# A change to a kernel

A Trainium2 kernel in raw Bass. Each change is traced through the code before it is run; then its result is given, and at the end why.

## The inputs

From the reference program:

~~~python
kernel_name = 'mk_gps_d1_gnn_r8_2c2545'
~~~

The reference program's inputs, by name, type and shape:

~~~text
x: float32 [6250, 256]
src: int32 [106250]
dst: int32 [106250]
L0_gnn_W0_0: float32 [256, 512]
L0_gnn_b0_0: float32 [512]
L0_gnn_W1_0: float32 [256, 512]
L0_gnn_b1_0: float32 [512]
L0_gnn_W0_1: float32 [512, 256]
L0_gnn_b0_1: float32 [256]
L0_gnn_W1_1: float32 [512, 256]
L0_gnn_b1_1: float32 [256]
L0_mix_Wq: float32 [256, 256]
L0_mix_bq: float32 [256]
L0_mix_Wk: float32 [256, 256]
L0_mix_bk: float32 [256]
L0_mix_Wv: float32 [256, 256]
L0_mix_bv: float32 [256]
L0_mix_Wfc: float32 [256, 256]
L0_mix_bfc: float32 [256]
L0_ffn_Wg: float32 [256, 8]
L0_ffn_bg: float32 [8]
L0_ffn_bias: float32 [8]
L0_ffn_W1: float32 [8, 256, 512]
L0_ffn_b1: float32 [8, 512]
L0_ffn_W2: float32 [8, 512, 256]
L0_ffn_b2: float32 [8, 256]
~~~

## The kernel

This version passes the check below. Parts that the changes do not touch are left out, as marked.

~~~python
import concourse.bass as bass
from concourse import mybir
from contextlib import ExitStack
F32, F16, I32 = mybir.dt.float32, mybir.dt.float16, mybir.dt.int32
U32, BF16 = mybir.dt.uint32, mybir.dt.bfloat16
ALU, ACT, AX = mybir.AluOpType, mybir.ActivationFunctionType, mybir.AxisListType
RADD = bass.bass_isa.ReduceOp.add
P = 128
N, D, F, EXPERTS, HEADS = 6250, 256, 512, 8, 8
EDGES = 106250
T = -(-N // P)
LAST = N - (T - 1) * P
# ... lines 13 to 20 left out
RB = 10
DA, DB, DJ = 8, 16, 13
ABLK = T + 1
STORE = ((0, 5), (5, 9), (9, 13))
TC = T + 3
QB = 4
Q = TC // QB
LEAD = 3
S = 2048.0
W = 7
HALF = ((0, 4), (4, 3))
OVROW = T * P
BLK = 256
NBLK = (2 * N + EXPERTS * (BLK - 1)) // BLK
REG = -(-(N + BLK) // BLK) * BLK
SPARE_ROW = EXPERTS * REG
ROWS = SPARE_ROW + BLK
GATE = 9
ROWW = 2 * D + 2 * GATE
CNT = 300
EPS = 1e-5
def gps_layer(nc, io):
    ctx = ExitStack()
    with ctx:
        ctx.enter_context(nc.allow_non_contiguous_dma(reason="bias columns"))
        def sb(name, shape, dt=F32):
            return ctx.enter_context(nc.sbuf_tensor(name, shape, dt))
        def sem(name):
            return ctx.enter_context(nc.semaphore(name))
        feat_dram = nc.dram_tensor("feat_dram", [(T + 1) * P, 2 * D], F16).ap()
        sum_dram = nc.dram_tensor("sum_dram", [(T + 2) * P, 2 * D], F32).ap()
        a_dram = nc.dram_tensor("a_dram", [T, P, ABLK * P], F16).ap()
        ends_dram = nc.dram_tensor("ends_dram", [2, P, E], I32).ap()
        w_dram = nc.dram_tensor("w_dram", [EXPERTS, P, 8 * F], F16).ap()
        rows_dram = nc.dram_tensor("rows_dram", [ROWS, ROWW // 2], F32).ap()
        xT_dram = nc.dram_tensor("xT_dram", [T * P, D], F32).ap()
        RW = sb("RW", [P, 2 * 8 * F + T * 2 * D], F16)
# ... lines 58 to 60 left out
        R3h = R3[:, :].bitcast(F16)
        class Words:
            def __init__(self):
                self.at = 0
            def i32(self, n):
                self.at += n
                assert self.at <= T * D, self.at
                return R3i[:, self.at - n:self.at]
            def f32(self, n):
                self.at += n
                assert self.at <= T * D, self.at
                return R3[:, self.at - n:self.at]
            def f16(self, n):
                n = -(-n // 2)
                self.at += n
                assert self.at <= T * D, self.at
                return R3h[:, 2 * (self.at - n):2 * self.at]
# ... lines 78 to 83 left out
        key1 = wr.f16(T * CAP)
        key2, ends = (wr.f16(T * CAP * 2).rearrange("p (c k) -> p c k", k=2) for _ in range(2))
# ... lines 86 to 88 left out
        same = wr.f16(PACK * CAP * CAP)
        ahead = wr.f16(PACK * CAP * CAP)
        wr.at = at_pairs
        below = wr.f16(T * NS)
        sampI = wr.i32(NS)
        sampF = wr.f16(NS)
        cntS = wr.f16(U)
        cntF = wr.f32(T)
        wr.at = at_pairs
        cover = wr.f16(T * TC)
        wr.at = 0
        digitI = wr.i32((T + 1) * TC)
        TT = sb("TT", [P, (T + 1) * TC], F16)
        TU = sb("TU", [P, (T + 1) * TC], F16)
        iotaR = sb("iotaR", [P, P], F16)
        iotaU = sb("iotaU", [P, U], F16)
        tiles = sb("tiles", [P, T])
        back = sb("back", [P, T])
        half = sb("half", [P, 1])
        earlier = sb("earlier", [P, CAP * CAP], F16)
        flip = sb("flip", [P, P], F16)
# ... lines 110 to 114 left out
        digitA = sb("digitA", [P, DA], F16)
        digitB = sb("digitB", [P, DB], F16)
        samej = sb("samej", [P, DJ * DB], F16)
        stepA = sb("stepA", [P, DA], F16)
        sameb = sb("sameb", [P, DB], F16)
# ... lines 120 to 122 left out
        stepT = sb("stepT", [P, DA], F16)
        iotaB = sb("iotaB", [P, P], F16)
        keys = [sb(f"keys{i}", [P, TC, 2], F16) for i in range(2)]
        ident16 = sb("ident16", [P, P], F16)
        ident = sb("ident", [P, P])
        zeros16 = sb("zeros16", [P, P], F16)
        neg4 = sb("neg4", [P, 4, P], F16)
        ones = sb("ones", [P, P])
# ... lines 131 to 135 left out
        bhs = sb("bhs", [P, 4])
        zb = sb("zb", [P, D])
        Ms = sb("Ms", [P, 2, D])
        degF = sb("degF", [P, T])
        rd1 = sb("rd1", [P, T])
        rd2 = sb("rd2", [P, T])
        sums = sb("sums", [P, 4])
        iota8 = sb("iota8", [P, 8])
        zeros32 = sb("zeros32", [P, ROWW // 2])
        toks = sb("toks", [P, T])
        turns = sb("turns", [P, NBLK])
        cred = sb("cred", [P, 2])
        iscA = sb("iscA", [P, EXPERTS])
        csA = sb("csA", [P, EXPERTS])
        b1A = sb("b1A", [P, EXPERTS * 4])
# ... lines 151 to 156 stand in the diff
        smalli = small[:, :].bitcast(I32)
        vals = small[:, 16:19]
        hsc, csc = small[:, 48:49], small[:, 49:50]
        unsc, ysc = small[:, 54:55], small[:, 55:56]
        sbh = small[:, 60:64]
        BIG = 17330
        big = sb("big", [P, BIG])
        bigh = big[:, :].bitcast(F16)
        bigi = big[:, :].bitcast(I32)
        def BB(q):
            return q % 4 if q < 12 else 4
        def blocks(q):
            return QB if q < Q - 1 else 2
        def Y4(i):
            return 4 + (i % 3 if i < 6 else 3)
        banks = [ctx.enter_context(nc.psum_tensor(f"bank{i}", [P, 512], F32)) for i in range(8)]
        bank0h = banks[0][:, :].bitcast(F16)
        class Space:
            def __init__(self, at=0):
                self.at = at
            def f32(self, *shape):
# ... lines 178 to 182 left out
                assert self.at <= BIG, self.at
                return ap
            def f16(self, *shape):
                n = 1
                for s in shape:
                    n *= s
                ap = bigh[:, 2 * self.at:2 * self.at + n]
                self.at += -(-n // 2)
                assert self.at <= BIG, self.at
                return ap
            def i32(self, *shape):
# ... lines 194 to 198 left out
                assert self.at <= BIG, self.at
                return ap
        sp1 = Space()
        OH = [sp1.f16(CAP * U) for _ in range(2)]
        at_L = sp1.at
        V = [sp1.f16(CAP * 2 * U) for _ in range(3)]
        R1 = [sp1.f16(CAP * P) for _ in range(2)]
        at_T = at_L + 4 * 2 * D
        sqs = big[:, at_T:at_T + 1024]
        base = [sp1.f16(U) for _ in range(2)]
        prod = sp1.f16(CAP * U)
        held = sp1.f32(CAP)
        rank2 = sp1.f16(CAP * 2).rearrange("p (c k) -> p c k", k=2)
        A12 = sp1.f16(2 * T * U).rearrange("p (k n) -> p k n", k=2)
# ... lines 213 to 221 left out
        assert sp2.at <= at_T
# ... lines 223 to 229 left out
        OT = [sp3b.f16(P * QB).rearrange("p (b m) -> p b m", b=QB) for _ in range(Q)]
        OU = [sp3b.f16(P * QB).rearrange("p (b m) -> p b m", b=QB) for _ in range(Q)]
        at_ab = 2 * sp3b.at
        Ab = [sp3b.f16(QB * P) for _ in range(Q)]
# ... lines 234 to 241 left out
        xrow = [sp3b.f16(ROWW) for _ in range(2)]
        xtg = sp3b.f16(2 * D)
        pick = [sp3b.f32(2 * 8).rearrange("p (k n) -> p k n", k=2) for _ in range(2)]
        oneh = [sp3b.f16(8) for _ in range(2)]
        seen = sp3b.f16(8)
# ... lines 247 to 256 left out
        gpart = sp3b.f16(2 * 24).bitcast(BF16).rearrange("p (k g n) -> p k g n", k=2, g=3)
        spo = Space(sp3b.at)
        oX = spo.f16(2 * D)
        oA = spo.f32(2 * D)
        oN = spo.f32(2 * D)
        oSel = spo.f16(P)
# ... lines 263 to 269 left out
        oHt, oHl = spd.f16(U), spd.f16(P)
        degT = spd.f32(P)
        spa = Space(spo.at)
        TTb = spa.f16((T + 1) * TC)
        oneA, oneB = spa.f16(TC * DA), spa.f16(TC * DB)
        keyb = spa.f16(TC * 2).rearrange("p (c k) -> p c k", k=2)
        assert spa.at <= spo.at + EXPERTS * D
        spz = Space(first_row)
        Z, Y = spz.f16(14 * DB), spz.f16(P)
        assert spz.at <= first_row + 2 * D
        sp4 = Space()
        hhi4, hlo4 = (sp4.f16(4 * W * P).rearrange("p (f n) -> p f n", f=4) for _ in range(2))
        h4 = [sp4.f32(4 * P) for _ in range(4)]
        WcP = [sp4.f16(4 * 2 * D).rearrange("p (f n) -> p f n", f=4) for _ in range(2)]
        xT4 = [sp4.f32(W * D) for _ in range(2)]
        ylo = sp4.f32(D)
        wraw = sp4.f32(4 * F)
        wsq = sp4.f32(2 * F)
        wout = sp4.f16(8 * F)
        braw = sp4.f32(4)
        sq3, nr3, nv3 = sp4.f32(3), sp4.f32(3), sp4.f32(3)
        ex3, cl3 = sp4.i32(3), sp4.f32(3)
# ... lines 292 to 301 stand in the diff
        yg = [sp5.f32(2 * D).rearrange("p (j n) -> p j n", j=2) for _ in range(2)]
        gates = sp5.f32(NBLK * 2 * GATE)
        wt = [sp5.f32(2) for _ in range(2)]
        to = [sp5.i32(2) for _ in range(2)]
        sp6 = Space()
        nbf, endf, dltf = (sp6.f32(8) for _ in range(3))
        cnti, nbi = sp6.i32(8), sp6.i32(8)
        tri8 = sp6.f32(8 * 8).rearrange("p (a b) -> p a b", a=8)
        past = sp6.f32(NBLK * 8).rearrange("p (b e) -> p b e", e=8)
        jump = sp6.f32(NBLK * 8).rearrange("p (b e) -> p b e", e=8)
        expf, rowf, row2, need, alike = (sp6.f32(NBLK) for _ in range(5))
        assert sp5.at <= first_row and sp6.at <= first_row, (sp5.at, sp6.at, first_row)
        TOP = BIG - (4 * NBLK + 8 + 8 + 8 * 8 + NBLK + 8 * 5 + 24 + 8 + 2 * P // 2 + 16)
        spt = Space(TOP)
        rowI, expI, padI, needI, clearI = spt.i32(NBLK), spt.i32(NBLK), spt.i32(8), spt.i32(NBLK), spt.i32(NBLK)
# ... lines 317 to 322 left out
        iotab = spt.f32(NBLK)
        base8 = spt.f32(8)
        lower, ones16 = spt.f16(P), spt.f16(P)
        assert spt.at <= BIG
        for s in (sp3b, spo, sp5, sp6):
            assert s.at <= TOP, (s.at, TOP)
        for s in (sp1, sp4):
            assert s.at <= lasting, (s.at, lasting)
        assert spo.at + EXPERTS * D <= TOP, (spo.at, TOP)
        bankh = [b[:, :].bitcast(F16) for b in banks]
        def w1(e, part, k, f):
            return RW[:, bass.ds(e * (8 * F) + (part * 2 * F + k * F + f * P), P)]
# ... lines 335 to 404 left out
        s_hr = sem("s_hr")
        s_hl = sem("s_hl")
        s_yp = sem("s_yp")
        s_yh = sem("s_yh")
        s_zc = sem("s_zc")
        s_yl = sem("s_yl")
# ... lines 411 to 425 left out
        s_l2 = sem("s_l2")
        s_lp = sem("s_lp")
        s_lr = sem("s_lr")
        s_we = sem("s_we")
        s_wg = sem("s_wg")
        s_gv = sem("s_gv")
        s_gp = sem("s_gp")
        s_lv = sem("s_lv")
        s_le = sem("s_le")
        s_g2 = sem("s_g2")
        s_oneh = sem("s_oneh")
        s_prefix = sem("s_prefix")
        s_slot2 = sem("s_slot2")
        s_cr = sem("s_cr")
        s_sx = [sem(f"s_sx{i}") for i in range(2)]
        s_tab = sem("s_tab")
        s_pad = sem("s_pad")
        s_b2 = sem("s_b2")
        s_xb = [sem(f"s_xb{i}") for i in range(2)]
        s_tx = sem("s_tx")
        s_xc = sem("s_xc")
        s_up = sem("s_up")
        s_ua = sem("s_ua")
        s_us = sem("s_us")
        s_dp = sem("s_dp")
        s_da = sem("s_da")
        s_yg = sem("s_yg")
        s_sum = [sem(f"s_sum{i}") for i in range(2)]
        s_x2 = sem("s_x2")
        block = ctx.enter_context(nc.Block())
        @block.sync
        def _(sp):
            sp.wait_ge(s_start, 1)
            zrows = zeros32[:, :].rearrange("p (a c) -> p a c", a=1).to_broadcast([P, 2, ROWW // 2])
            v = io["dst"][0:(P - 1) * E].rearrange("(p c) -> p c", c=E)
            sp.dma_start(eD[0:112, 0:E], v[0:112, :]).then_inc(s_edges, 16)
            sp.dma_start(eD[112:127, 0:E], v[112:127, :]).then_inc(s_edges, 16)
            sp.dma_start(eD[127:128, 0:LASTE],
                         io["dst"][(P - 1) * E:EDGES].rearrange("(a n) -> a n", a=1)).then_inc(s_edges, 16)
            sp.dma_start(xin[0], io["x"][0:P, :]).then_inc(s_x[0], 16)
            sp.dma_start(xin[1], io["x"][P:2 * P, :]).then_inc(s_x[1], 16)
            def stretch(t):
# ... lines 468 to 470 left out
                r = sp.value_load(winI[0:1, t:t + 1], min_val=0, max_val=EDGES - WIN)
# ... lines 472 to 506 left out
            sp.dma_start(rows_dram[SPARE_ROW:ROWS, :].rearrange("(p j) c -> p j c", j=2), zrows).then_inc(s_pad, 16)
            with sp.Fori(0, T) as t:
# ... lines 509 to 513 left out
            def load4(g, par):
                rows4 = xT_dram[g * (W * P):(g + 1) * (W * P), :] if isinstance(g, int) else \
                    xT_dram[bass.ds(g * (W * P), W * P), :]
                sp.dma_start(xT4[par].rearrange("p (t c) -> p t c", t=W),
# ... lines 518 to 523 left out
            with sp.Fori(1, T // W // 2) as k:
                for par in range(2):
                    sp.wait_ge(s_yp, k * (2 * W) + par * W)
                    load4(2 * k + par, par)
            sp.wait_ge(s_yp, T - W)
            load4(T // W - 1, 0)
            sp.wait_ge(s_yp, W + T)
            sp.wait_ge(s_wst, 16 * EXPERTS)
            sp.wait_ge(s_yl, 1 + T)
# ... lines 533 to 535 left out
            def load_a(t, par, free=None):
                if free is not None:
                    sp.wait_ge(s_ap[1], free)
                for h, (n0, n1) in enumerate(((0, 6 * QB * P), (6 * QB * P, ABLK * P))):
                    rows_a = a_dram[t, :, n0:n1] if isinstance(t, int) else \
# ... lines 541 to 555 left out
            with sp.Fori(0, T // 2 - 1) as k:
                for i in range(2):
                    t = 2 * k + i + 1
                    load_a(t + 1, i, t)
                    rows_x(t)
            load_a(T - 1, 0, T - 2)
            rows_x(T - 2)
            sp.wait_ge(s_xrf, T)
            sp.dma_start(xres[0:LAST, :], io["x"][(T - 1) * P:N, :]).then_inc(s_xr, 16)
            sp.dma_start(io["out"][(T - 2) * P:(T - 1) * P, :], R3[:, (T - 2) * D:(T - 1) * D]).then_inc(s_x2, 16)
            sp.wait_ge(s_xrf, T + 1)
            sp.dma_start(io["out"][(T - 1) * P:N, :], R3[0:LAST, (T - 1) * D:T * D]).then_inc(s_x2, 16)
            sp.wait_ge(s_tab, 1)
            for e in range(EXPERTS):
                r = sp.value_load(padI[0:1, e:e + 1], min_val=0, max_val=SPARE_ROW - BLK)
                sp.dma_start(rows_dram[bass.ds(r, BLK), :].rearrange("(p j) c -> p j c", j=2), zrows)\
                  .then_inc(s_pad, 16)
# ... lines 573 to 591 stand in the diff
            allow = dict(allow_small_or_imprecise_dtypes=True)
            nc.gpsimd.iota(zrow[:, :], [[0, 1]], base=OVROW, channel_multiplier=1, **allow)
            nc.gpsimd.iota(iotaR[:, :], [[1, P]], base=0, channel_multiplier=0, **allow)
            nc.gpsimd.iota(iotaU[:, :], [[1, U]], base=0, channel_multiplier=0, **allow)
            nc.gpsimd.iota(turns[:, :], [[32, NBLK // 2], [32, 2]], base=0, channel_multiplier=0, **allow)
            nc.gpsimd.iota(toks[:, :], [[-P, T]], base=N, channel_multiplier=-1, **allow)
            nc.gpsimd.iota(tiles[:, :], [[1, T]], base=0, channel_multiplier=0, **allow)
            nc.gpsimd.iota(back[:, :], [[-1, T]], base=T, channel_multiplier=0, **allow)
            nc.gpsimd.iota(digitA[:, :], [[DB, DA]], base=0, channel_multiplier=0, **allow)
            nc.gpsimd.iota(digitB[:, :], [[1, DB]], base=0, channel_multiplier=0, **allow)
            nc.gpsimd.iota(lane[:, :], [[0, 1]], base=0, channel_multiplier=1)
            nc.gpsimd.memset(samej[:, :], 1.0)
            nc.gpsimd.memset(ones16, 1.0)
            nc.gpsimd.memset(earlier[:, :], 1.0)
            nc.gpsimd.memset(flip[:, :], 0.0)
# ... lines 607 to 627 left out
            nc.gpsimd.memset(ident16[:, :], 0.0)
            nc.gpsimd.memset(ones[:, :], 1.0)
# ... lines 630 to 633 left out
            nc.gpsimd.iota(iotab, [[1, NBLK]], base=0, channel_multiplier=0, **allow)
# ... lines 635 to 638 left out
            for m in (ident, ident16):
# ... lines 640 to 653 left out
            def wait(s, n):
                pool.drain()
                pool.wait_ge(s, n)
                nc.gpsimd.tensor_tensor(pwait[:, 0:1], ones[:, 0:1], ones[:, 0:1], ALU.add)
            def overflow(L):
                if L == 0:
# ... lines 660 to 666 left out
                    wait(s_ends, 96)
                pool.dma_start(feat_dram[0:T * P, :].rearrange("(t p) c -> p t c", p=P),
                               R2[:, :].rearrange("p (t c) -> p t c", t=T)).then_inc(s_of[L], 16)
                pool.dma_start(feat_dram[T * P:(T + 1) * P, :], zeros32[:, 0:D].bitcast(F16)).then_inc(s_of[L], 16)
# ... lines 671 to 674 left out
                wait(s_of[L], 64)
                with pool.Fori(0, E) as c:
                    for i in range(2):
# ... lines 678 to 680 left out
                        wait(s_oi[L], m * 16 + 16)
                        wait(s_oj[L], m * 16 + 16)
# ... lines 683 to 686 left out
                        wait(s_o5v[L], m + 1)
                        pool.indirect_dma_start(out=sum_dram, out_offset=bass.IndirectOffsetOnAxis(ap=ow, axis=0),
                                                in_=oN, in_offset=None).then_inc(s_os[L], 16)
                        wait(s_os[L], m * 16 + 16)
                with pool.Fori(0, T) as t:
                    pool.dma_start(oA, sum_dram[bass.ds(t * P, P), :]).then_inc(s_ol[L], 16)
                    wait(s_o6[L], t + 1)
            lacking = pool.value_load(flag[0:1, 0:1])
# ... lines 695 to 700 left out
            def expert(e, first):
                if not first:
                    wait(s_wst, e * 16)
# ... lines 704 to 712 left out
                wait(s_wq, e + 1)
                nc.gpsimd.partition_all_reduce(nr3, sq3, P, RADD).then_inc(s_wr, 1)
                wait(s_wh, e + 1)
                wait(s_wo, e + 1)
# ... lines 717 to 719 left out
            with pool.Fori(1, EXPERTS) as e:
                expert(e, False)
            pool.wait_ge(s_yl, 1 + T)
# ... lines 723 to 728 left out
                pool.dma_start(RW[:, e * 8 * F:(e + 1) * 8 * F], w_dram[e, :, :]).then_inc(s_we, 16)
            pool.wait_ge(s_yp, W + T)
            for e in range(2):
                weights(e)
            def scatter(t, par, rows=P):
                wait(s_slot2, t + 1)
                for k in range(2):
                    pool.indirect_dma_start(
                        out=rows_dram, out_offset=bass.IndirectOffsetOnAxis(ap=slot2[par][0:rows, k:k + 1], axis=0),
                        in_=xrow[par].bitcast(F32)[0:rows, :], in_offset=None).then_inc(s_sx[par], 16)
            with pool.Fori(0, T // 2) as k:
                scatter(2 * k, 0)
                scatter(2 * k + 1, 1)
            scatter(T - 1, 0, LAST)
            pool.wait_ge(s_ap[1], T)
# ... lines 744 to 767 stand in the diff
        def _(dve):
            v = nc.vector
            v.memset(eD[:, LASTE:E], OVROW).then_inc(s_start, 1)
            v.memset(small[:, 2:3], 0.0).then_inc(s_xtc, 1)
            v.memset(small[:, 13:14], 0.0).then_inc(s_st[0], 16)
            v.memset(small[:, 14:15], 0.0).then_inc(s_st[1], 16)
            v.memset(small[:, 46:47], 0.0).then_inc(s_st[2], 16)
            v.memset(small[:, 3:4], 0.0).then_inc(s_ac, 1)
            v.memset(small[:, 4:5], 0.0).then_inc(s_an[0], 1)
            v.memset(small[:, 5:6], 0.0).then_inc(s_an[1], 1)
            v.memset(small[:, 6:7], 0.0).then_inc(s_zc, 3)
            v.memset(small[:, 7:8], 0.0).then_inc(s_xrf, 1)
            v.memset(small[:, 8:9], 0.0).then_inc(s_da, 2)
            v.memset(small[:, 9:10], 0.0).then_inc(s_us, 4)
            v.memset(small[:, 59:60], 0.0).then_inc(s_cr, 1)
# ... lines 783 to 797 left out
            v.tensor_scalar(half[:, :], zrow[:, :], float(OVROW + P // 2), None, ALU.is_ge)
# ... lines 799 to 822 left out
            def prepare(g):
# ... lines 824 to 841 left out
                v.scalar_tensor_tensor(out=tile(movF), in0=tile(ownF), scalar=half[:, 0:1],
# ... lines 843 to 1026 left out
            def digits(t):
                v.tensor_scalar(keyb, deep(TTb[:, bass.ds(t * TC, TC)], [P, TC, 2]), 1.0, None, ALU.mult)
                dve.drain()
                if not isinstance(t, int):
# ... lines 1031 to 1118 left out
            def filed2(t, par):
                head = xrow[par].bitcast(F32)[:, D:D + GATE]
# ... lines 1121 to 1134 left out
            def tables():
                dve.wait_ge(s_prefix, T + 1)
                v.tensor_scalar(cnti, banks[6][:, CNT:CNT + 8], float(BLK - 1), None, ALU.add)
# ... lines 1138 to 1144 left out
                v.tensor_scalar(dltf, nbf, -float(BLK), float(REG), ALU.mult, ALU.add)
# ... lines 1146 to 1148 left out
                v.tensor_tensor(past, deep(iotab, [P, NBLK, 8]), wide(endf, [P, NBLK, 8]), ALU.is_ge)
                dve.drain()
                v.tensor_tensor(jump, past, wide(dltf, [P, NBLK, 8]), ALU.mult)
# ... lines 1152 to 1154 left out
                v.tensor_scalar(need, expf, 2.0, 1.0, ALU.min, ALU.add)
                v.memset(alike[:, 0:1], 0.0)
                v.tensor_tensor(alike[:, 1:NBLK], expf[:, 1:NBLK], expf[:, 0:NBLK - 1], ALU.is_equal)
                v.tensor_scalar(expI, expf, float(EXPERTS - 1), None, ALU.min)
                dve.drain()
                v.scalar_tensor_tensor(out=row2, in0=iotab, scalar=float(BLK), in1=rowf, op0=ALU.mult, op1=ALU.add)
                dve.drain()
                v.scalar_tensor_tensor(out=clearI, in0=alike, scalar=-32.0, in1=turns[:, :], op0=ALU.mult, op1=ALU.add)
                v.tensor_scalar(needI, need, 16.0, None, ALU.mult)
                v.tensor_scalar(rowI, row2, float(SPARE_ROW), None, ALU.min)
                dve.drain()
                v.memset(small[:, 59:60], 0.0).then_inc(s_tab, 1)
            def overflow(L, rd):
                with dve.Fori(0, E) as c:
# ... lines 1169 to 1210 left out
                with dve.Fori(0, T) as t:
# ... lines 1212 to 1221 left out
            lacking = dve.value_load(flag[0:1, 0:1])
# ... lines 1223 to 1243 left out
            with dve.Fori(1, T) as t:
# ... lines 1245 to 1248 left out
            def tile4(n, i):
# ... lines 1250 to 1253 left out
                dve.wait_ge(s_yl, n + 1)
                v.scalar_tensor_tensor(out=ylo, in0=bank[:, 0:D], scalar=ysc, in1=R2[:, bass.ds(n * 2 * D, D)],
                                       op0=ALU.mult, op1=ALU.subtract).then_inc(s_zc, 1)
            def low4(g):
                for h, (t0, tn) in enumerate(HALF):
                    for f in range(4):
                        dve.wait_ge(s_hr, g * 8 + 4 * h + f + 5)
# ... lines 1261 to 1297 left out
            with dve.Fori(0, T // W) as g:
                low4(g)
                for i in range(W):
                    tile4(g * W + i, i)
# ... lines 1302 to 1317 left out
            dve.wait_ge(s_yp, W + T)
            dve.wait_ge(s_yl, 1 + T)
# ... lines 1320 to 1340 left out
            with dve.Fori(1, T // 2) as k:
# ... lines 1342 to 1344 left out
            slots2(T - 2, 1)
            low2(T - 1, 0)
            filed2(T - 2, 1)
            logits2(T - 1, 0, LAST)
            slots2(T - 1, 0)
            filed2(T - 1, 0)
            dve.drain()
            v.memset(small[:, 57:58], 0.0).then_inc(s_oneh, 1)
            tables()
            def split5(b, par):
                dve.wait_ge(s_dp, b + 1)
                for h in range(2):
                    dve.wait_ge(s_ua, b * 2 + (4 + h + 1))
                    sl = slice(h * 2 * BLK, (h + 1) * 2 * BLK)
                    v.tensor_copy(hhi[par][:, sl], h32[par][:, sl])
                    dve.drain()
                    v.tensor_tensor(hlo[par][:, sl], h32[par][:, sl], hhi[par][:, sl], ALU.subtract)\
# ... lines 1362 to 1368 stand in the diff
                v.tensor_scalar(to[par], gates[:, bass.ds(b * (2 * GATE), GATE + 1)][:, 0:GATE + 1:GATE],
                                -1.0, float(N), ALU.mult, ALU.add)
                v.tensor_scalar(wt[par], gates[:, bass.ds(b * (2 * GATE) + e + 1, GATE + 1)][:, 0:GATE + 1:GATE],
                                1.0, None, ALU.mult)
                dve.wait_ge(s_dp, b + 3)
                v.scalar_tensor_tensor(out=y5[par].rearrange("p (j n) -> p j n", j=2),
                                       in0=banks[6 + par][:, :].rearrange("p (j n) -> p j n", j=2),
                                       scalar=csA[:, bass.ds(e, 1)],
                                       in1=b2b[:, bass.ds(e, 1), :].to_broadcast([P, 2, D]),
                                       op0=ALU.mult, op1=ALU.add).then_inc(s_da, 1)
            dve.wait_ge(s_b2, 16)
            split5(0, 0)
            for b in range(2):
                split5(b + 1, 1 - b)
                leave5(b, b, 0)
            with dve.Fori(1, NBLK // 2 - 1) as k:
                for par in range(2):
                    split5(2 * k + par + 1, 1 - par)
                    leave5(2 * k + par, par, k)
            split5(NBLK - 1, 1)
            leave5(NBLK - 2, 0, NBLK // 2 - 1)
            leave5(NBLK - 1, 1, NBLK // 2 - 1)
        @block.scalar
        def _(act):
# ... lines 1393 to 1399 stand in the diff
                act.wait_ge(s_before, t + 1)
                if t >= 2:
                    act.wait_ge(s_rank, t - 1)
                a.activation(base[t % 2], banks[t % 2][:, 0:U], ACT.Copy).then_inc(s_base, 1)
            def table1(t):
                act.wait_ge(s_filed, t + 1)
                a.activation(A12[:, :, t * U:(t + 1) * U],
                             banks[2 + t % 2][:, 0:2 * U].rearrange("p (u k) -> p k u", k=2), ACT.Copy)\
                 .then_inc(s_table, 1)
            def place1(t):
                act.wait_ge(s_xt, t + 2)
                if t >= 2:
                    act.wait_ge(s_xT[t % 2], 16 * (t // 2))
                a.activation(xst[t % 2], banks[5][:, 0:D], ACT.Copy).then_inc(s_xtc, 1)
            def deviation1(t):
# ... lines 1415 to 1420 left out
                a.activation(sums[:, 1:2], sums[:, 0:1], ACT.Copy, scale=-1.0 / D)
# ... lines 1422 to 1432 left out
            def parts1(t):
                normal1(t)
                a.activation(R2[:, bass.ds(t * 2 * D, D)], xs[:, 0:D], ACT.Copy, scale=S).then_inc(s_xhi, 1)
# ... lines 1436 to 1439 left out
                a.activation(R2[:, bass.ds(t * 2 * D + D, D)], xlo, ACT.Copy, scale=S).then_inc(s_xlo, 1)
# ... lines 1441 to 1455 left out
            a.activation(cred[:, 1:2], ones[:, 0:1], ACT.Copy).then_inc(s_sq, 1)
            act.wait_ge(s_sp, 1)
            a.activation(small[:, 40:45], banks[3][:, 0:5], ACT.Sqrt).then_inc(s_sr, 1)
            def evac(t, q):
# ... lines 1460 to 1466 left out
                a.activation(Ab[q][:, 0:n], banks[BB(q)][:, 0:n], ACT.Copy).then_inc(s_ab, 1)
            def copy(L, t, bank):
                act.wait_ge(s_ap[L], t + 1 if L else (t + 1) * Q + Q)
                act.wait_ge(s_an[L], t + 1)
                a.activation(aggr, bank[:, :], ACT.Copy).then_inc(s_ag[L], 1)
# ... lines 1472 to 1474 left out
            def high2(t, par, half):
                act.wait_ge(s_n2, t + 1)
                if half is not None:
                    act.wait_ge(s_sx[par], half * 32)
                a.activation(xrow[par][:, 0:D], x2n, ACT.Copy, scale=S).then_inc(s_h2, 1)
            def turned2(t):
                act.wait_ge(s_t2, t + 1)
                a.activation(xtg, bankh[6][:, 0:2 * D], ACT.Copy).then_inc(s_g2, 1)
# ... lines 1483 to 1495 left out
            def aggregate(L):
# ... lines 1497 to 1500 left out
                if L == 0:
                    with act.Fori(0, T // 2) as k:
                        iterate(0, 2 * k + 1, None, banks[7])
                        iterate(0, 2 * k + 2, None, banks[5])
                else:
                    iterate(1, 1, (0, 0, None), banks[7])
                    iterate(1, 2, (1, 1, None), banks[5])
                    with act.Fori(1, T // 2) as k:
# ... lines 1509 to 1515 left out
            def squares(e):
# ... lines 1517 to 1523 left out
                a.activation(cred[:, 1:2], ones[:, 0:1], ACT.Copy).then_inc(s_wq, 1)
# ... lines 1525 to 1528 left out
            def highs(e):
                act.wait_ge(s_wc, e + 1)
                sf = sc6.bitcast(F32)
                for j in range(2):
                    last = a.activation(wout[:, 2 * j * 2 * F:(2 * j + 1) * 2 * F], wraw[:, j * 2 * F:(j + 1) * 2 * F],
                                        ACT.Copy, scale=sf[:, j:j + 1])
# ... lines 1535 to 1537 left out
            a.activation(WcP[0], Wc[:, :, :], ACT.Copy, scale=csc).then_inc(s_ch, 1)
# ... lines 1539 to 1541 left out
            with act.Fori(0, T // W) as g:
                for h, (t0, tn) in enumerate(HALF):
                    for f in range(4):
                        j = 4 * h + f
                        act.wait_ge(s_hp, g * 8 + j + 1)
                        if j == 0:
                            act.wait_ge(s_yp, g * W + W)
                        act.wait_ge(s_hl, g * 8 + j + 1)
                        a.activation(hhi4[:, f, t0 * P:(t0 + tn) * P], banks[f][:, 0:tn * P], ACT.Relu,
                                     bias=sbh[:, f:f + 1], scale=hsc)
                        a.activation(h4[f][:, 0:tn * P], banks[f][:, 0:tn * P], ACT.Relu,
                                     bias=sbh[:, f:f + 1], scale=hsc).then_inc(s_hr, 1)
                for i in range(W):
                    n = g * W + i
                    act.wait_ge(s_yp, n + 1 + W)
                    a.activation(R2[:, bass.ds(n * 2 * D, D)],
                                 banks[Y4(i)][:, 0:D], ACT.Copy, scale=ysc).then_inc(s_yh, 1)
                    act.wait_ge(s_zc, n + 4)
                    a.activation(R2[:, bass.ds(n * 2 * D + D, D)], ylo, ACT.Copy, scale=S).then_inc(s_yl, 1)
                    if i == 0:
                        squares(g + 1)
                    if i == 2:
                        norms(g + 1)
                    if i == 4:
# ... lines 1566 to 1576 stand in the diff
                    if f % 2 == 0:
                        act.wait_ge(s_up, b * 2 + (4 + f // 2 + 1))
                        act.wait_ge(s_us, b * 2 + (f // 2 + 1))
                    last = a.activation(h32[par][:, f * BLK:(f + 1) * BLK],
                                 banks[2 * par + f // 2][:, (f % 2) * BLK:(f % 2 + 1) * BLK], ACT.Relu,
                                 bias=b1A[:, bass.ds(e * 4 + f, 1)], scale=iscA[:, bass.ds(e, 1)])
                    if f % 2 == 1:
                        last.then_inc(s_ua, 1)
            act.wait_ge(s_tab, 1)
            def gate5(b, par):
                act.wait_ge(s_da, b + 3)
# ... lines 1588 to 1605 stand in the diff
                gate5(b, b % 2)
        @block.tensor
        def _(pe):
# ... lines 1609 to 1615 stand in the diff
            def before1(t, par):
                pe.wait_ge(s_oh, t + 1)
                if t >= 2:
                    pe.wait_ge(s_base, t - 1)
                for c in range(CAP):
                    last = mm(banks[par][:, 0:U], lower, OH[par][:, c * U:(c + 1) * U], start=(c == 0), stop=(c == CAP - 1))
                last.then_inc(s_before, 1)
            def file1(t, par):
                pe.wait_ge(s_val, t + 1)
                pe.wait_ge(s_rank, t + 1)
                if t >= 2:
                    pe.wait_ge(s_table, t - 1)
                for c in range(CAP):
                    last = mm(banks[2 + par][:, 0:2 * U], R1[par][:, c * P:(c + 1) * P],
                              V[t % 3][:, c * 2 * U:(c + 1) * 2 * U], start=(c == 0), stop=(c == CAP - 1))
# ... lines 1631 to 1658 left out
            mm(banks[4][:, 0:1], ones[:, :], small[:, 56:57], start=True, stop=True).then_inc(s_fp, 1)
# ... lines 1660 to 1703 left out
            mm(banks[4][:, 0:D], ones[0:1, :], rows[0:1, ZB, :], start=True, stop=True).then_inc(s_pm, 1)
            pe.wait_ge(s_sq, 1)
            mm(banks[3][:, 0:5], ones[:, :], small[:, 35:40], start=True, stop=True).then_inc(s_sp, 1)
# ... lines 1707 to 1709 left out
            lacking = pe.value_load(flag[0:1, 0:1])
            def overflow(L):
                if L == 0:
                    mm(banks[2][0:T, 0:P], zeros16[:, 0:T], zeros16[:, :], start=True, stop=False)
                with pe.Fori(0, E) as c:
# ... lines 1715 to 1743 left out
            def hist(t):
                pe.wait_ge(s_hvec, 4 * t + 1)
                if not isinstance(t, int):
# ... lines 1747 to 1761 left out
            def transposed(t):
                pe.wait_ge(s_an[0], t + 2)
                if isinstance(t, int):
# ... lines 1765 to 1770 left out
            def transposed2(t, par):
# ... lines 1772 to 1774 left out
                for c in range(4):
                    last = nc.tensor.transpose(bankh[6][:, c * P:(c + 1) * P], xrow[par][:, c * P:(c + 1) * P],
                                               ident16[:, :])
# ... lines 1778 to 1804 left out
            def tile2(t, par, half, last, before, bank):
                pe.wait_ge(s_ag[1], t + 1)
                for q in range(Q):
                    if q in (0, 6):
                        pe.wait_ge(s_A[par][q // 6], half * 16 + 16)
# ... lines 1810 to 1818 left out
            def tiles1():
                tile1(0, banks[5], False)
                with pe.Fori(0, T // 2) as k:
                    tile1(2 * k + 1, banks[7])
                    tile1(2 * k + 2, banks[5])
            def tiles2():
# ... lines 1825 to 1828 left out
                with pe.Fori(1, T // 2) as k:
# ... lines 1830 to 1843 left out
            def hidden(g, par, need):
                pe.wait_ge(s_x4[par], need)
                for h, (t0, tn) in enumerate(HALF):
                    xv = xT4[par][:, t0 * D:(t0 + tn) * D].rearrange("p (t k n) -> p t k n", t=tn, k=2)
                    av = R3[:, bass.ds(g * (W * D) + t0 * D, tn * D)].rearrange("p (t k n) -> p t k n", t=tn, k=2)
                    for f in range(4):
                        j = 4 * h + f
                        pe.wait_ge(s_hr, g * 8 + j + 1)
# ... lines 1852 to 1858 left out
                for i in range(W):
                    n = g * W + i
# ... lines 1861 to 1864 left out
                    for f in range(4):
                        for n2, (hp, wp) in enumerate(((hhi4, 0), (hhi4, 1), (hlo4, 0))):
                            mm(o[:, :], hp[:, f, i * P:(i + 1) * P], WcP[wp][:, f, :],
# ... lines 1868 to 1871 left out
                    last.then_inc(s_yp, 1)
            with pe.Fori(0, T // W // 2) as k2:
                for par in range(2):
                    hidden(2 * k2 + par, par, 16 * k2 + 16)
            hidden(T // W - 1, 0, 16 * (T // W // 2 + 1))
            pe.wait_ge(s_yl, 1 + T)
            pe.wait_ge(s_zc, 3 + T)
            with pe.If(lacking > 0):
                overflow(1)
            pe.wait_ge(s_gs, 1)
            pe.wait_ge(s_gv, 1)
            mm(banks[7][:, 0:8], ones[0:1, :], grows[0:1, 2, :], start=True, stop=True).then_inc(s_gp, 1)
            tiles2()
            before2(T - 2, 1)
            transposed2(T - 1, 0)
            gate(T - 1)
            before2(T - 1, 0)
            pe.wait_ge(s_oneh, T + 1)
            mm(banks[6][:, CNT:CNT + 8], ones16, seen, start=True, stop=True).then_inc(s_prefix, 1)
# ... lines 1891 to 1907 stand in the diff
                    o = banks[2 * par + f // 2][:, (f % 2) * BLK:(f % 2 + 1) * BLK]
# ... lines 1909 to 1915 stand in the diff
            def down5(b, par):
                e = pe.value_load(expI[0:1, bass.ds(b, 1)], min_val=0, max_val=EXPERTS - 1)
                pe.wait_ge(s_us, b * 2 + 6)
                pe.wait_ge(s_da, b + 1)
                for j in range(2):
                    n = 0
                    for f in range(4):
                        for hp, wp in ((hhi, 0), (hhi, 1), (hlo, 0)):
                            last = mm(banks[6 + par][:, j * D:(j + 1) * D],
                                      hp[par][:, f * BLK + j * P:f * BLK + (j + 1) * P], w2(e, wp, f),
# ... lines 1926 to 1940 stand in the diff
        "L0_gnn_b0_1", "L0_gnn_W1_1", "L0_gnn_b1_1", "L0_mix_Wq", "L0_mix_bq", "L0_mix_Wk", "L0_mix_bk",
        "L0_mix_Wv", "L0_mix_bv", "L0_mix_Wfc", "L0_mix_bfc", "L0_ffn_Wg", "L0_ffn_bg", "L0_ffn_bias",
        "L0_ffn_W1", "L0_ffn_b1", "L0_ffn_W2", "L0_ffn_b2"]
def kernel(**inputs):
    import numpy as _np
    import concourse.bacc as _bacc
    from concourse import mybir as _mybir
    from concourse.bass_utils import run_bass_kernel_spmd as _run
    nc = _bacc.Bacc("TRN2", target_bir_lowering=False, num_devices=1)
    arrays, io = {}, {}
    for name in _INS:
        a = _np.ascontiguousarray(inputs[name])
        arrays[f"in_{name}_dram"] = a
        io[name] = nc.dram_tensor(f"in_{name}_dram", a.shape, _mybir.dt.from_np(a.dtype), kind="ExternalInput").ap()
    io["out"] = nc.dram_tensor("out_dram", (N, D), _mybir.dt.float32, kind="ExternalOutput").ap()
# ... lines 1956 to 1958 left out
~~~

## The check

Each version is built for the chip and then run in the instruction-level simulator with its race detector on. The run must end, and the outputs must be finite and agree with the reference within bounds. A version can fail by a data race, a semaphore race, a deadlock, NaN or inf, wrong values, a read of memory that it has not written, or a refusal by the build. The simulator fills memory that was never written with NaN and refuses most reads of bytes that still belong to an earlier tile.

## Change 1, to the kernel above

~~~diff
--- before.py
+++ after.py
@@ -151,6 +151,7 @@
         zrow = sb("zrow", [P, 1])
         flag = sb("flag", [P, 1], I32)
         pwait = sb("pwait", [P, 1])
+        clear = sb("clear", [P, NBLK])
         offs = sb("offs", [P, 1])
         rstd = sb("rstd", [P, 1])
         small = sb("small", [P, 64])
@@ -292,10 +293,7 @@
         ab6, sc6 = sp4.i32(6), sp4.i32(6)
         b2b = big[:, spo.at:spo.at + EXPERTS * D].rearrange("p (e n) -> p e n", e=EXPERTS)
         sp5 = Space()
-        xbr = [sp5.f16(2 * ROWW) for _ in range(2)]
-        xb5 = [r.rearrange("p (j n) -> p j n", j=2) for r in xbr]
-        xbg = [r.bitcast(F32).rearrange("p (j n) -> p j n", j=2)[:, :, D:D + GATE] for r in xbr]
-        xt5 = [sp5.f16(4 * BLK).rearrange("p (c n) -> p c n", c=4) for _ in range(2)]
+        xt5 = [sp5.f16(4 * BLK).rearrange("p (c n) -> p c n", c=4) for _ in range(4)]
         h32 = [sp5.f32(4 * BLK) for _ in range(2)]
         hhi, hlo = ([sp5.f16(4 * BLK) for _ in range(2)] for _ in range(2))
         y5 = [sp5.f32(2 * D) for _ in range(2)]
@@ -573,19 +571,21 @@
             sp.wait_ge(s_sx[0], 32 * ((T + 1) // 2))
             sp.wait_ge(s_sx[1], 32 * (T // 2))
             sp.wait_ge(s_pad, 16 * (1 + EXPERTS))
-            def load5(b, par):
-                sp.wait_ge(s_xc, b + 1)
-                n = sp.value_load(needI[0:1, bass.ds(b, 1)], min_val=16, max_val=48)
-                r = sp.value_load(rowI[0:1, bass.ds(b, 1)], min_val=0, max_val=SPARE_ROW)
+            def load5(b):
+                n = sp.value_load(needI[0:1, b:b + 1], min_val=16, max_val=48)
+                r = sp.value_load(rowI[0:1, b:b + 1], min_val=0, max_val=SPARE_ROW)
                 sp.wait_ge(s_we, n)
-                sp.dma_start(xbr[par].bitcast(F32),
-                             rows_dram[bass.ds(r, BLK), :].rearrange("(p j) c -> p (j c)", j=2))\
-                  .then_inc(s_xb[par], 16)
-            for b in range(4):
-                load5(b, b % 2)
-            with sp.Fori(2, NBLK // 2) as k:
-                for par in range(2):
-                    load5(2 * k + par, par)
+                if b >= 4:
+                    sp.wait_ge(s_up, 2 * (b - 4) + 6)
+                for c in range(4):
+                    sp.dma_start_transpose(out=xt5[b % 4][:, c, :],
+                                           in_=rows_dram.bitcast(F16)[bass.ds(r, BLK), c * P:(c + 1) * P])\
+                      .then_inc(s_xb[b % 2], 16)
+                sp.dma_start(gates[:, b * 2 * GATE:(b + 1) * 2 * GATE].rearrange("p (j n) -> p j n", j=2),
+                             rows_dram[bass.ds(r, BLK), D:D + GATE].rearrange("(j p) n -> p j n", j=2))\
+                  .then_inc(s_xc, 16)
+            for b in range(NBLK):
+                load5(b)
             sp.wait_ge(s_x2, 16 * T)
         @block.gpsimd
         def _(pool):
@@ -744,24 +744,21 @@
             pool.dma_start(RW[:, 2 * 8 * F:EXPERTS * 8 * F].rearrange("p (e c) -> p e c", c=8 * F),
                            w_dram[2:EXPERTS, :, :].rearrange("e p c -> p e c")).then_inc(s_we, 16)
             def returned(b, par):
-                static = isinstance(b, int)
-                wait(s_yg, b + 3)
-                if not static:
-                    n = pool.value_load(clearI[0:1, bass.ds(b, 1)], min_val=32, max_val=16 * NBLK)
-                    wait(s_sum[1 - par], n)
+                if b >= 4:
+                    n = pool.value_load(clearI[0:1, b:b + 1], min_val=32, max_val=16 * NBLK)
+                    pool.wait_ge(s_sum[1 - par], n)
+                    nc.gpsimd.tensor_tensor(clear[:, b:b + 1], ones[:, 0:1], ones[:, 0:1], ALU.add)
                 elif b:
-                    wait(s_sum[1 - par], 32 * ((b + 1) // 2))
+                    pool.wait_ge(s_sum[1 - par], 32 * ((b + 1) // 2))
+                pool.wait_ge(s_yg, b + 3)
                 for j in range(2):
                     pool.indirect_dma_start(
                         out=io["out"], out_offset=bass.IndirectOffsetOnAxis(ap=to[par][:, j:j + 1], axis=0),
                         in_=yg[par][:, j, :], in_offset=None, bounds_check=N - 1, oob_is_err=False,
                         compute_op=ALU.add).then_inc(s_sum[par], 16)
             pool.wait_ge(s_x2, 16 * T)
-            for b in range(4):
+            for b in range(NBLK):
                 returned(b, b % 2)
-            with pool.Fori(2, NBLK // 2) as k:
-                for par in range(2):
-                    returned(2 * k + par, par)
             for i in range(2):
                 pool.wait_ge(s_sum[i], 16 * NBLK)
         @block.vector
@@ -1362,7 +1359,7 @@
                      .then_inc(s_us, 1)
             def leave5(b, par, times):
                 e = dve.value_load(expI[0:1, bass.ds(b, 1)], min_val=0, max_val=EXPERTS - 1)
-                dve.wait_ge(s_xc, b + 3)
+                dve.wait_ge(s_xc, 16 * b + 16)
                 dve.wait_ge(s_yg, b + 1)
                 if not isinstance(times, int) or times:
                     dve.wait_ge(s_sum[par], 32 * times)
@@ -1393,7 +1390,7 @@
             a = nc.scalar
             act.wait_ge(s_const, 2)
             for n, c in ((1, s_xlo), (4, s_ab), (2, s_ag[0]), (2, s_ag[1]),
-                         (4, s_hr), (1, s_yl), (4, s_ua), (2, s_xc), (2, s_yg)):
+                         (4, s_hr), (1, s_yl), (4, s_ua), (2, s_yg)):
                 a.activation(cred[:, 0:1], ones[:, 0:1], ACT.Copy).then_inc(c, n)
                 act.drain()
             def base1(t):
@@ -1566,11 +1563,6 @@
                         highs(g + 1)
             act.wait_ge(s_yp, W + T)
             aggregate(1)
-            def turn5(b, par):
-                act.wait_ge(s_tx, b + 3)
-                act.wait_ge(s_up, b * 2 + 2)
-                a.activation(gates[:, bass.ds(b * (2 * GATE), 2 * GATE)].rearrange("p (j n) -> p j n", j=2), xbg[par], ACT.Copy)
-                a.activation(xt5[par].rearrange("p c n -> p (c n)"), bankh[4 + par][:, :], ACT.Copy).then_inc(s_xc, 1)
             def relu5(b, par):
                 e = act.value_load(expI[0:1, bass.ds(b, 1)], min_val=0, max_val=EXPERTS - 1)
                 for f in range(4):
@@ -1588,18 +1580,14 @@
                 for j in range(2):
                     last = a.activation(yg[par][:, j, :], y5[par][:, j * D:(j + 1) * D], ACT.Copy, scale=wt[par][:, j:j + 1])
                 last.then_inc(s_yg, 1)
-            turn5(0, 0)
-            turn5(1, 1)
             relu5(0, 0)
             for b in range(2):
                 relu5(b + 1, 1 - b)
-                turn5(b + 2, b)
                 if b:
                     gate5(0, 0)
             with act.Fori(1, NBLK // 2 - 1) as k:
                 for par in range(2):
                     relu5(2 * k + par + 1, 1 - par)
-                    turn5(2 * k + par + 2, par)
                     gate5(2 * k + par - 1, 1 - par)
             relu5(NBLK - 1, 1)
             for b in range(NBLK - 3, NBLK):
@@ -1609,7 +1597,7 @@
             mm = nc.tensor.matmul
             pe.wait_ge(s_const, 2)
             for n, c in ((1, s_xt), (Q, s_bl), (Q, s_ap[0]),
-                         (W, s_yp), (2, s_dp), (2, s_tx), (4, s_up)):
+                         (W, s_yp), (2, s_dp), (4, s_up)):
                 mm(banks[6][:, 0:P], zeros16[:, :], zeros16[:, :], start=True, stop=True).then_inc(c, n)
             for h in range(2):
                 mm(banks[6 + h][:, :], zeros16[:, :], zeros16[:, 0:1].to_broadcast([P, 512]), start=True, stop=False)
@@ -1891,17 +1879,9 @@
             pe.wait_ge(s_ag[1], 2 + T)
             pe.wait_ge(s_lr, 1 + T)
             pe.wait_ge(s_tab, 1)
-            def turned5(b, par, half):
-                pe.wait_ge(s_xb[par], half * 16 + 16)
-                pe.wait_ge(s_xc, b + 1)
-                for c in range(4):
-                    for j in range(2):
-                        last = nc.tensor.transpose(bankh[4 + par][:, (2 * c + j) * P:(2 * c + j + 1) * P],
-                                                   xb5[par][:, j, c * P:(c + 1) * P], ident16[:, :])
-                last.then_inc(s_tx, 1)
-            def up5(b, par):
+            def up5(b, par, i4, need):
                 e = pe.value_load(expI[0:1, bass.ds(b, 1)], min_val=0, max_val=EXPERTS - 1)
-                pe.wait_ge(s_xc, b + 3)
+                pe.wait_ge(s_xb[par], need)
                 for f in range(4):
                     if f % 2 == 0:
                         pe.wait_ge(s_ua, b * 2 + (f // 2 + 1))
@@ -1909,7 +1889,7 @@
                     n = 0
                     for k in range(2):
                         for wp, xp in ((0, 0), (0, 1), (1, 0)):
-                            last = mm(o, w1(e, wp, k, f), xt5[par][:, 2 * xp + k, :], start=(n == 0), stop=(n == 5))
+                            last = mm(o, w1(e, wp, k, f), xt5[i4][:, 2 * xp + k, :], start=(n == 0), stop=(n == 5))
                             n += 1
                     if f % 2 == 1:
                         last.then_inc(s_up, 1)
@@ -1926,15 +1906,16 @@
                                       start=(n == 0), stop=(n == 11))
                             n += 1
                 last.then_inc(s_dp, 1)
-            turned5(0, 0, 0)
-            turned5(1, 1, 0)
-            up5(0, 0)
-            with pe.Fori(0, NBLK // 2 - 1) as k:
-                for par in range(2):
-                    up5(2 * k + par + 1, 1 - par)
-                    turned5(2 * k + par + 2, par, k + 1)
-                    down5(2 * k + par, par)
-            up5(NBLK - 1, 1)
+            assert NBLK % 4 == 0
+            up5(0, 0, 0, 64)
+            with pe.Fori(0, NBLK // 4 - 1) as k:
+                for i in range(4):
+                    up5(4 * k + i + 1, (i + 1) % 2, (i + 1) % 4, 128 * k + 64 * ((i + 1) // 2 + 1))
+                    down5(4 * k + i, i % 2)
+            for b in range(NBLK - 4, NBLK - 2):
+                up5(b + 1, (b + 1) % 2, (b + 1) % 4, 64 * ((b + 1) // 2 + 1))
+                down5(b, b % 2)
+            up5(NBLK - 1, 1, 3, 64 * (NBLK // 2))
             down5(NBLK - 2, 0)
             down5(NBLK - 1, 1)
 _INS = ["x", "src", "dst", "L0_gnn_W0_0", "L0_gnn_b0_0", "L0_gnn_W1_0", "L0_gnn_b1_0", "L0_gnn_W0_1",
~~~

### Trace

1. Hunks in order.
 - New SBUF tensor `clear` [128, NBLK] F32.
 - `sp5`: `xbr`, `xb5`, `xbg` go; `xt5` grows from 2 to 4 buffers, so every later `sp5` offset shifts.
 - SP `load5`: unrolled, four `dma_start_transpose` into `xt5[b % 4]` on `s_xb[b % 2]`, one gates DMA on `s_xc`, WAR wait on `s_up`.
 - Pool `returned`: unrolled, raw waits, writes `clear[:, b]`.
 - DVE `leave5`: waits `s_xc` at 16b+16.
 - ACT: the `s_xc` credit of 2 and `turn5` go.
 - PE: the `s_tx` credit and `turned5` go; `up5` takes `i4, need`; the loop is unrolled by 4.

2. Constants. NBLK = (12500 + 8*255)//256 = 14540//256 = 56, so `assert NBLK % 4 == 0` holds. ROWW = 530 f16, REG = 6656, T = 49.

3. Space in `sp5`. Removed: 2*530 = 1060 words. Added: 2*512 = 1024 words. `sp5.at` falls by 36, so both its asserts still hold. `clear` costs 224 bytes per partition; many allocations are left out, so the SBUF total cannot be formed.

4. Transpose operands. The source is [256 rows, 128 columns] of 2-byte elements in DRAM and the destination is [128, 256] in SBUF, issued from SP. The Trainium skill's DMA page asks for HWDGE, an SBUF destination, a 2-byte dtype and a partition count that is a multiple of 16, and all hold. It also asks for 32-byte alignment: inside `big` the offsets are multiples of 512 bytes, but the base of `big` depends on unseen allocations. No other stream transposes by DMA in the printed code. Rows reach at most SPARE_ROW + 256 = ROWS, in bounds.

5. Is the token order still consistent? Before, column j*128+p held row 2p+j. Now column n holds row n, so `down5` slice j, partition p is row j*128+p. The gates DMA uses `"(j p) n -> p j n"`, the same row. F32 columns D:D+9 are f16 columns 512 to 529, where `filed2` places `head`. The values match.

6. Do the early DMA writes hit live bytes? `xt5` occupies words 0 to 2047. Gates start at 2048+2048+2048+1024+1024 = 8192 and end at 9200. `xt5` may overlay layer-1 buffers and `sp6`. SP waits `s_tab`, which follows `tables()` and its drains. That follows `s_prefix` at T+1, incremented by a PE matmul after all of `tiles2()` and the last gate. SP also waits for all scatters on `s_sx`, which closes reads of `xrow`. `first_row` bounds `sp5`. No live byte is found.

7. WAR on `xt5[b % 4]`. Load b waits `s_up` at 2(b-4)+6. With credit 4 and 2 per block, `up5(b-4)` leaves 4+2(b-3) = 2(b-4)+6. For b=4 that is 6, after `up5(0)`; for b=55 it is 108, after `up5(51)`. Exact.

8. PE loop. k runs 0 to 12, so up blocks 1 to 52 and down blocks 0 to 51. The tail does up 53 with down 52, up 54 with down 53, then up 55, down 54 and down 55. Thresholds: b=0 is 64, b=1 is 64, b=2 is 128, b=27 (k=6, i=2) is 768+128 = 896 = 64*14, b=55 is 1792. As totals these agree with four transposes of 16 per block on each parity. No count is short, so no hang arises here.

9. Removed waits. `up5(0)` no longer waits for ACT's `turn5(0)`, which followed `aggregate(1)`. Banks 0 to 3 are written next; PE has waited `s_ag[1]` 2+T, `s_lr` 1+T and `s_tab`. Printed layer-1 ACT reads use banks 5, 7 and 6. Weights still reach PE through `sp.wait_ge(s_we, n)`, then the load, then `s_xb`. Banks 4 and 5 lose their only late user. `s_tx` is left without a printed waiter.

10. Pool `returned`. For b=4, `turns` is 64 and an alike block gives 32, within `min_val=32`. For b=5 it is 96 or 64. The `s_sum` wait and the `s_yg` wait both precede the scatter-add in Pool order, and each `clear` column is written once, so dropping the drain leaves no rewrite of one address. `to[par]` is rewritten only after `s_sum[par]` reaches 32*times. Closed by that wait in `leave5`.

11. Can an intermediate `s_xb` threshold be met by the wrong DMAs? Loads 0 to 3 have no `s_up` wait, and their `s_we` waits do not depend on earlier loads. Load 0 puts four transposes on `s_xb[0]`; load 2 puts four more on the same semaphore with nothing between that waits for load 0. `up5(0)` then does `pe.wait_ge(s_xb[par], need)` with 64. The Trainium skill's DMA page states that two in-flight DMAs sharing one semaphore let an intermediate wait pass early, since each engine posts its own +1, and that completion on an issuing queue is not FIFO. So 60 from load 0 plus 4 from load 2 meet 64 while part of `xt5[0]` is unwritten.

12. Does steady state close it? Load b+2 waits only for `up5(b-2)`, so it may be in flight while `up5(b)` waits. Block 4 against block 6: load 6 needs `up5(2)` only. The overlap persists on both parities.

13. The old code kept one load per semaphore: load 2 waited `s_xc` at 3, which came from `turn5(0)`, after PE had waited for load 0 on `s_xb[0]`. Removing that wait removes the order.

14. `s_xc` is worse: one semaphore carries the gates DMAs of up to four or more blocks. `dve.wait_ge(s_xc, 16 * b + 16)` at b=0 needs 16, and blocks 1 to 3 can supply part of it. The `s_xb` wait does not cover the gates DMA, which is issued after the transposes.

15. Counter-evidence. `s_we` is waited at 16, 32 or 48 in the passing code, and the bulk weight load follows `weights(1)` with no printed wait on `s_we` between. The body lines before the weight DMA are left out. A checker that orders increments of one queue would accept both patterns, which leaves room for a pass.

16. Weighing. Values, counts, buffer reuse and Pool order hold. The fault carried by the printed lines is that increments of different unordered DMAs can meet the intermediate waits on `s_xb` and `s_xc`, first at `up5(0)` with 64. Build refusal of the transpose, or of SBUF space, is a smaller risk. The forecast is a semaphore race on `s_xb`, or on `s_xc` just after.

Verdict before the run: it fails with a semaphore race (chance of passing: 42 in 100).

### Result

The version failed with a semaphore race.

~~~text
SemaphoreRace: SP (I-1314) increments semaphore 234:s_xb0 from 64 to 80 and is not ordered after PE (I-14653)'s wait for it >= 64, which can be met by SP (I-1222) (incremented it to 16), SP (I-1227) (incremented it to 32), SP (I-1232) (incremented it to 48), SP (I-1237) (incremented it to 64) and also by SP (I-1227) (incremented it to 32), SP (I-1232) (incremented it to 48), SP (I-1237) (incremented it to 64) and this update: on hardware the wait may pass after either.
~~~

## Trying a fix

Steps 11 and 12 found this: PE's wait for `s_xb0` >= 64 accepts load 0's transposes, or three of them plus load 2's first, SP (I-1314). Step 14's `s_xc` wait is mended too. One semaphore per `xt5` slot, gates included, closes both through `s_up`.

~~~diff
--- before.py
+++ after.py
@@ -440,7 +440,5 @@
         s_pad = sem("s_pad")
         s_b2 = sem("s_b2")
-        s_xb = [sem(f"s_xb{i}") for i in range(2)]
-        s_tx = sem("s_tx")
-        s_xc = sem("s_xc")
+        s_xb = [sem(f"s_xb{i}") for i in range(4)]
         s_up = sem("s_up")
         s_ua = sem("s_ua")
@@ -581,8 +579,8 @@
                     sp.dma_start_transpose(out=xt5[b % 4][:, c, :],
                                            in_=rows_dram.bitcast(F16)[bass.ds(r, BLK), c * P:(c + 1) * P])\
-                      .then_inc(s_xb[b % 2], 16)
+                      .then_inc(s_xb[b % 4], 16)
                 sp.dma_start(gates[:, b * 2 * GATE:(b + 1) * 2 * GATE].rearrange("p (j n) -> p j n", j=2),
                              rows_dram[bass.ds(r, BLK), D:D + GATE].rearrange("(j p) n -> p j n", j=2))\
-                  .then_inc(s_xc, 16)
+                  .then_inc(s_xb[b % 4], 16)
             for b in range(NBLK):
                 load5(b)
@@ -1360,5 +1358,4 @@
             def leave5(b, par, times):
                 e = dve.value_load(expI[0:1, bass.ds(b, 1)], min_val=0, max_val=EXPERTS - 1)
-                dve.wait_ge(s_xc, 16 * b + 16)
                 dve.wait_ge(s_yg, b + 1)
                 if not isinstance(times, int) or times:
@@ -1882,5 +1879,5 @@
             def up5(b, par, i4, need):
                 e = pe.value_load(expI[0:1, bass.ds(b, 1)], min_val=0, max_val=EXPERTS - 1)
-                pe.wait_ge(s_xb[par], need)
+                pe.wait_ge(s_xb[i4], need)
                 for f in range(4):
                     if f % 2 == 0:
@@ -1908,13 +1905,13 @@
                 last.then_inc(s_dp, 1)
             assert NBLK % 4 == 0
-            up5(0, 0, 0, 64)
+            up5(0, 0, 0, 80)
             with pe.Fori(0, NBLK // 4 - 1) as k:
                 for i in range(4):
-                    up5(4 * k + i + 1, (i + 1) % 2, (i + 1) % 4, 128 * k + 64 * ((i + 1) // 2 + 1))
+                    up5(4 * k + i + 1, (i + 1) % 2, (i + 1) % 4, 80 * k + 80 * ((i + 1) // 4 + 1))
                     down5(4 * k + i, i % 2)
             for b in range(NBLK - 4, NBLK - 2):
-                up5(b + 1, (b + 1) % 2, (b + 1) % 4, 64 * ((b + 1) // 2 + 1))
+                up5(b + 1, (b + 1) % 2, (b + 1) % 4, 80 * ((b + 1) // 4 + 1))
                 down5(b, b % 2)
-            up5(NBLK - 1, 1, 3, 64 * (NBLK // 2))
+            up5(NBLK - 1, 1, 3, 80 * (NBLK // 4))
             down5(NBLK - 2, 0)
             down5(NBLK - 1, 1)
~~~

Each block adds 5 * 16 = 80 to its slot, and load b + 4 follows `up5(b)`'s wait through `s_up`. `leave5(b)` follows the gates DMA through `s_xb`, `s_up` and `s_ua`, the last awaited by `split5(b)`. Dropping `s_tx` and `s_xc` keeps the semaphore total level. A left-out use of either, or a hidden race in the unrolled `returned` or in the early overlay of layer-1 buffers, remains the risk; a pass is likelier. Chance of passing: 78 in 100.

The patched version passed the check.

The patched version passed the check, though it was not run on a chip. The pass confirms that one semaphore per `xt5` slot removes the reported race. It does not prove the gates hunk or the dropped wait in `leave5` alone. The patch cures the fault and keeps the four-deep prefetch. It adds one order that the matmuls do not need: `up5` now also waits for the gates DMA, whose data its matmuls do not read.

## Why change 1 failed

The rule is that DMAs in flight on one semaphore can meet an intermediate wait early, because each engine posts its own increments; the Trainium skill's DMA page states it. An increment that the wait did not count is safe when ordered after that wait or after the increments it counted. Before the change, the wait on `s_xc` in `load5` gave that order. A chip could be harmed too: PE could multiply an `xt5[0]` not fully written (not run).

The trace in hindsight. The forecast was right. Step 11 decided it, and step 13 named the lost order. Step 15's doubt, "A checker that orders increments of one queue would accept both patterns", is settled for these SP transposes: they are not ordered. Its `s_we` doubt rested on left-out lines and stays open. The second fault, `s_xc` at 16 in step 14, was not reported in the failing run; by the same rule it stood, and the patched version has removed it by moving the gates DMA to `s_xb[b % 4]`. Steps 4 and 6 left alignment and overlay partly to unseen lines; the pass of the patched version shows no build refusal or simulator fault there.

To carry over. When a change deepens DMA prefetch, check for each wait on a DMA semaphore that every increment it does not count is ordered after that wait or after the increments it counts. One semaphore per in-flight slot gives this when the slot's next load is ordered after the wait for all DMAs of its previous load.
